# A change to a kernel

A Trainium2 kernel in Tile. Each change is traced through the code before it is run; then its result is given, and at the end why.

## The inputs

The reference program's inputs, by name, type and shape:

~~~text
L0_attn_x: float32 [16, 256, 128]
L0_attn_W_qkv: float32 [128, 384]
L0_attn_ln_gamma: float32 [8]
L0_attn_ln_beta: float32 [8]
L0_attn_W_proj: float32 [128, 128]
L0_attn_b_proj: float32 [128]
L0_ffn_Wqkv: float32 [6, 128, 3072]
L0_ffn_q_scale: float32 [6, 64]
L0_ffn_k_scale: float32 [6, 64]
L0_ffn_Wo: float32 [6, 1024, 128]
L0_ffn_ln_g: float32 [6, 128]
L0_ffn_ln_b: float32 [6, 128]
L0_ffn_W1: float32 [6, 128, 682]
L0_ffn_b1: float32 [6, 682]
L0_ffn_W2: float32 [6, 341, 128]
L0_ffn_b2: float32 [6, 128]
~~~

## The kernel

This version passes the check below. Lines that stand in the diff are not repeated here, as marked.

~~~python
from contextlib import ExitStack
import numpy as np
import concourse.bass as bass
import concourse.tile as tile
from concourse import mybir
from concourse.masks import make_identity
from concourse._compat import with_exitstack
F32 = mybir.dt.float32
FR = mybir.dt.float32r
HP = mybir.dt.float16
BF = mybir.dt.bfloat16
AF = mybir.ActivationFunctionType
ALU = mybir.AluOpType
AX = mybir.AxisListType
# ... lines 15 to 20 stand in the diff
H = 16
EPS = 1e-5
QPRE = 2.0
# ... lines 24 to 30 stand in the diff
    tc: tile.TileContext,
    x_in,
    w0,
    g0,
    be0,
    wp0,
    bp0,
    wqkv,
    qsc,
    ksc,
    wo,
    lng,
    lnb,
    w1,
    b1,
    w2,
# ... lines 47 to 52 stand in the diff
):
    nc = tc.nc
    V, S, G, T = nc.vector, nc.scalar, nc.gpsimd, nc.tensor
# ... lines 56 to 65 stand in the diff
    V.tensor_copy(identb, ident)
    onesm = const.tile([128, 128], F32, name="onesm")
    G.memset(onesm, 1.0 / 128.0)
    epst = const.tile([128, 1], F32, name="epst")
    G.memset(epst, EPS)
    maskf = const.tile([128, 3, 96], F32, name="maskf")
# ... lines 72 to 77 stand in the diff
    dma(gkt, gk)
    xg = [const.tile([128, GB, 2, 4, 32], F32, name=f"xg{g}") for g in range(NG)]
    r1d = [dpool.tile([128, 1024], F32, name=f"r1d{g}") for g in range(NG)]
    S.preload_act_table_set("natural_log_exp_and_others")
    def first_attention(pool):
        w0r = pool.tile([128, 384], F32, name="w0r", bufs=1)
        dma(w0r, w0)
        w0hl = pool.tile([128, 2, 384], FR, name="w0hl", bufs=1)
        V.tensor_copy(w0hl[:, 0], w0r)
        V.tensor_tensor(w0hl[:, 1], w0r, w0hl[:, 0].bitcast(F32), ALU.subtract)
        wp = pool.tile([128, 2, 128], F32, name="wp", bufs=1)
        for c in range(2):
            dma(wp[c * 64 : c * 64 + 64], wp0)
        gam = pool.tile([128, 8], F32, name="gam", bufs=1)
        bet = pool.tile([128, 8], F32, name="bet", bufs=1)
        bpt = pool.tile([128, 1], F32, name="bpt", bufs=1)
        selt = pool.tile([128, 4], F32, name="selt", bufs=1)
        dma(gam, g0.partition_broadcast(128))
        dma(bet, be0.partition_broadcast(128))
        dma(bpt, bp0.rearrange("(c o) -> c o", o=1))
        dma(selt, sel4)
        v0 = [pool.tile([128, 2, 8, 18], HP, name=f"v0_{t}", bufs=1) for t in range(8)]
        for t in range(8):
            G.memset(v0[t][:, 0, :, 16:18], 1.0)
# ... lines 102 to 111 stand in the diff
            V.tensor_scalar(mu, mu, 1.0 / 128.0, None, ALU.mult)
            xc = pool.tile([128, 8, 128], F32, name="xc0")
            V.tensor_tensor(xc, xt, mu.unsqueeze(2).to_broadcast([128, 8, 128]), ALU.subtract)
            sq = pool.tile([128, 2048], F32, name="sq0", bufs=1)
            S.activation(sq[:, 0:1024], xc.rearrange("p a b -> p (a b)"), AF.Square)
            rs = pool.tile([128, 8], F32, name="rs")
            V.tensor_reduce(rs, sq[:, 0:1024].rearrange("p (a b) -> p a b", a=8), AX.X, ALU.add)
            S.activation(rs, rs, AF.Ln, bias=epst, scale=1.0 / 128.0)
            S.activation(rs, rs, AF.Exp, scale=-0.5)
            V.tensor_tensor(xc, xc, rs.unsqueeze(2).to_broadcast([128, 8, 128]), ALU.mult)
            xnt = pool.tile([128, 2, 8, 128], FR, name="xnt")
            xgf = xg[g].rearrange("p b j s t -> p (b j) (s t)")
            for hb in range(2):
                pt = psm.tile([128, 4, 128], F32, name="pm")
                for t in range(4):
                    T.transpose(pt[:, t], xc[:, hb * 4 + t], ident)
                S.copy(xnt[:, 0, hb * 4 : hb * 4 + 4], pt)
                V.tensor_tensor(
                    xnt[:, 1, hb * 4 : hb * 4 + 4], pt, xnt[:, 0, hb * 4 : hb * 4 + 4].bitcast(F32), ALU.subtract
                )
                pt = psm.tile([128, 4, 128], F32, name="pm")
                for t in range(4):
                    T.transpose(pt[:, t], xt[:, hb * 4 + t], ident)
                S.copy(xgf[:, hb * 4 : hb * 4 + 4], pt)
            qk = pool.tile([128, 8, 256], F32, name="qk")
            for t in range(8):
                pq = psp.tile([128, 512], F32, name="pp")
                for n, (a, b) in enumerate(((0, 0), (0, 1), (1, 0))):
                    T.matmul(pq[:, 0:384], xnt[:, a, t], w0hl[:, b], start=(n == 0), stop=(n == 2))
                S.copy(qk[:, t], pq[:, 0:256])
                pv = pq[:, 256:384].rearrange("p (m e) -> p m e", m=8)
                S.activation(v0[t][:, 0, :, 0:16], pv, AF.Copy, scale=VPRE)
                V.scalar_tensor_tensor(v0[t][:, 1, :, 0:16], pv, VPRE, v0[t][:, 0, :, 0:16], ALU.mult, ALU.subtract)
            qk3 = qk.rearrange("p t (h d) -> p (t h) d", d=8)
            sm = pool.tile([128, 256], F32, name="sm")
            V.tensor_reduce(sm, qk3, AX.X, ALU.add)
            V.tensor_scalar(sm, sm, 0.125, None, ALU.mult)
            V.tensor_tensor(qk3, qk3, sm.unsqueeze(2).to_broadcast([128, 256, 8]), ALU.subtract)
            sq = pool.tile([128, 2048], F32, name="sq0", bufs=1)
            S.activation(sq, qk.rearrange("p t f -> p (t f)"), AF.Square)
            V.tensor_reduce(sm, sq.rearrange("p (a b) -> p a b", b=8), AX.X, ALU.add)
            S.activation(sm, sm, AF.Ln, bias=epst, scale=0.125)
            S.activation(sm, sm, AF.Exp, scale=-0.5)
            V.tensor_tensor(qk3, qk3, sm.unsqueeze(2).to_broadcast([128, 256, 8]), ALU.mult)
            G.tensor_tensor(qk3, qk3, gam.unsqueeze(1).to_broadcast([128, 256, 8]), ALU.mult)
            G.tensor_tensor(qk3, qk3, bet.unsqueeze(1).to_broadcast([128, 256, 8]), ALU.add)
            qm = pool.tile([128, 2, 16, 2, 64], F32, name="qm", bufs=1)
            kt0 = pool.tile([128, 16, 64], F32, name="kt0", bufs=1)
            for hb in range(2):
                pt = psm.tile([128, 4, 128], F32, name="pm")
                for t in range(4):
                    T.transpose(pt[:, t], qk[:, hb * 4 + t, 0:128], ident)
                for m in range(4):
                    S.activation(
                        qm[:, m // 2, hb * 8 : hb * 8 + 8, m % 2],
                        pt.rearrange("p t (c q) -> p (t c) q", c=2),
                        AF.Copy,
                        scale=selt[:, m : m + 1],
                    )
                pt = psm.tile([128, 4, 128], F32, name="pm")
                for t in range(4):
                    T.transpose(pt[:, t], qk[:, hb * 4 + t, 128:256], ident)
                V.tensor_copy(kt0[:, hb * 8 : hb * 8 + 8], pt.rearrange("p t (c q) -> p (t c) q", c=2))
            for tp in range(4):
                phl = [pool.tile([128, 2, 8, 2, 64], HP, name=f"phl0{n}") for n in range(2)]
                for gg in range(4):
                    r = 32 * gg
                    ps = pss.tile([128, 2, 4, 64], F32, name="ps")
                    for mm in range(2):
                        for c4 in range(4):
                            ch = 4 * tp + c4
                            T.matmul(
                                ps[:, mm, c4],
                                qm[r : r + 32, mm, ch].rearrange("p v q -> p (v q)"),
                                kt0[r : r + 32, ch],
                                start=True,
                                stop=True,
                            )
                    nm = pool.tile([128, 2, 4], F32, name="nm0")
                    V.tensor_reduce(nm, ps, AX.X, ALU.max, negate=True)
                    pf = pool.tile([128, 2, 4, 64], F32, name="pf0")
                    for mm in range(2):
                        for c4 in range(4):
                            S.activation(pf[:, mm, c4], ps[:, mm, c4], AF.Exp, bias=nm[:, mm, c4 : c4 + 1])
                    for n in range(2):
                        ph = phl[n][:, 0, gg * 2 : gg * 2 + 2]
                        pfn = pf[:, :, 2 * n : 2 * n + 2]
                        V.tensor_copy(ph, pfn)
                        G.tensor_tensor(phl[n][:, 1, gg * 2 : gg * 2 + 2], pfn, ph, ALU.subtract)
                for n in range(2):
                    t = 2 * tp + n
                    pt0 = pool.tile([128, 16, 128], HP, name="pt0")
                    nc.sync.dma_start_transpose(pt0, phl[n].rearrange("p l m c k -> p (l m c k)"))
                    o0 = pool.tile([128, 2, 8, 8], F32, name="o0")
                    for c in range(2):
                        r = 64 * c
                        po = pso.tile([128, 8, 18], F32, name="po")
                        for gm in range(8):
                            for q, (a, b) in enumerate(((0, 0), (0, 1), (1, 0))):
                                T.matmul(
                                    po[:, gm],
                                    pt0[r : r + 64, a * 8 + gm],
                                    v0[t][r : r + 64, b, gm],
                                    start=(q == 0),
                                    stop=(q == 2),
                                )
                        rc = pool.tile([128, 8], F32, name="rc0")
                        V.reciprocal(rc, po[:, :, 16])
                        for hp in range(2):
                            r = 64 * hp
                            V.tensor_tensor(
                                o0[r : r + 64, c],
                                po[r : r + 64, :, hp * 8 : hp * 8 + 8],
                                rc[r : r + 64].unsqueeze(2).to_broadcast([64, 8, 8]),
                                ALU.mult,
                            )
                    pt = psm.tile([128, 512], F32, name="pm")
                    T.transpose(pt[:, 0:128], o0.rearrange("p c a b -> p (c a b)"), ident)
                    ot0 = pool.tile([128, 128], F32, name="ot0")
                    S.copy(ot0, pt[:, 0:128])
                    for c in range(2):
                        py = psm.tile([128, 512], F32, name="pm")
                        for hp in range(2):
                            T.matmul(
                                py[:, 0:64],
                                wp[c * 64 : c * 64 + 64, hp],
                                ot0[c * 64 : c * 64 + 64, hp * 64 : hp * 64 + 64],
                                start=(hp == 0),
                                stop=(hp == 1),
                            )
                        y0 = pool.tile([128, 64], F32, name="y0")
                        S.activation(y0, py[:, 0:64], AF.Identity, bias=bpt, scale=1.0 / VPRE)
                        xv = xgf[:, t, c * 64 : c * 64 + 64]
                        V.tensor_tensor(xv, xv, y0, ALU.add)
            dma(r1d[g], xg[g].rearrange("p b j s t -> p (b j s t)"))
            layernorm_d(pool, xg[g].rearrange("p b j s t -> p (b j s t)"), xg[g].rearrange("p b j s t -> p (b j s t)"))
# ... lines 248 to 295 stand in the diff
                for hf in range(2):
                    a, b = hf * 32, 32 - hf * 32
# ... lines 298 to 417 stand in the diff
                    maskb[:, kind : kind + 1].to_broadcast([128, 4, 96]),
# ... lines 419 to 519 stand in the diff
                )
            return pm
        for k in range(2):
# ... lines 523 to 565 stand in the diff
    half = np.arange(0, 64, 2, dtype=f)
    inv_freq = (f(1.0) / np.power(f(10000.0), (half / f(64)).astype(f))).astype(f)
    t = np.arange(256, dtype=f)
    ang = (t[:, None] * inv_freq[None, :]).astype(f)
    cos = np.cos(ang.astype(np.float64))
    sin = np.sin(ang.astype(np.float64))
    base = ((half + f(0.4 * 64)) / f(1.4 * 64)).astype(f).astype(np.float64)
    power = ((t - 128) / 16).astype(np.float64)
# ... lines 574 to 580 stand in the diff
        for s in range(2):
            m = scale[rows] * fr * QPRE if s == 0 else KPRE / (scale[rows] * fr)
            tabs[:, s, pt, 0] = np.concatenate([cos[rows] * m, cos[rows] * m], -1)
# ... lines 584 to 605 stand in the diff
    "L0_attn_ln_gamma",
    "L0_attn_ln_beta",
    "L0_attn_W_proj",
    "L0_attn_b_proj",
    "L0_ffn_Wqkv",
    "L0_ffn_q_scale",
    "L0_ffn_k_scale",
    "L0_ffn_Wo",
    "L0_ffn_ln_g",
    "L0_ffn_ln_b",
    "L0_ffn_W1",
    "L0_ffn_b1",
    "L0_ffn_W2",
    "L0_ffn_b2",
]
_OUTS = [((16, 256, 128), "float32")]
def kernel(**inputs):
    import concourse.bacc as _bacc
    from concourse.bass_utils import run_bass_kernel_spmd as _run
    nc = _bacc.Bacc("TRN2", target_bir_lowering=False, num_devices=1)
    arrays, args = {}, []
    def add(name, a):
        a = np.ascontiguousarray(a)
        arrays[name] = a
        args.append(nc.dram_tensor(name, a.shape, mybir.dt.from_np(a.dtype), kind="ExternalInput").ap())
    for name in _INS:
        a = np.asarray(inputs[name])
        if name == "L0_attn_W_proj":
            a = a.reshape(8, 2, 8, 128).transpose(0, 2, 1, 3).reshape(64, 2, 128)
        if name == "L0_ffn_Wo":
            a = a.reshape(DEPTH, 4, 2, 2, 64, 128).transpose(0, 2, 4, 1, 3, 5).reshape(DEPTH, 128, 8, 128)
        add(f"in_{name}_dram", a)
    for name, a in _constants().items():
        add(f"const_{name}_dram", a)
# ... lines 640 to 646 stand in the diff
    return got[0]
~~~

## The check

Each version is built for the chip and then run in the instruction-level simulator with its race detector on. The run must end, and the outputs must be finite and agree with the reference within bounds. A version can fail by a data race, a semaphore race, a deadlock, NaN or inf, wrong values, a read of memory that it has not written, or a refusal by the build. The simulator fills memory that was never written with NaN and refuses most reads of bytes that still belong to an earlier tile. Tile gives a tile its slot at its first write; tiles of one tag take their slots in the order in which the code first writes them, while other ready work may be reordered; a deadlock over slots is found when the kernel is built.

## Change 1, to the kernel above

~~~diff
--- before.py
+++ after.py
@@ -15,6 +15,11 @@
 PSUM = bass.MemoryType.PSUM
 DEPTH = 6
 LAYERS = 6
+WB = 2
+NV = 3
+LAG_S, LAG_A, LAG_W = 1, 2, 3
+OFF_S, OFF_A, OFF_W, OFF_F = 0.2, 0.4, 0.5, 0.3
+ACCUM = ((), ())
 NB = 16
 NG = 4
 GB = 4
@@ -24,7 +29,6 @@
 KPRE = 4.0
 VPRE = 16.0
 WOPRE = 64.0
-SLOT = (0, 1, 3, 2)
 @with_exitstack
 def kernel_body(
     ctx: ExitStack,
@@ -47,6 +51,7 @@
     b2,
     tabs,
     masks,
+    maskt,
     gk,
     sel4,
     out,
@@ -56,10 +61,12 @@
     dma = nc.sync.dma_start
     const = ctx.enter_context(tc.tile_pool(name="const", bufs=1))
     dpool = ctx.enter_context(tc.tile_pool(name="dram", bufs=1, space=bass.MemoryType.DRAM))
-    psp = ctx.enter_context(tc.tile_pool(name="psp", bufs=3, space=PSUM))
-    pss = ctx.enter_context(tc.tile_pool(name="pss", bufs=2, space=PSUM))
+    psp = ctx.enter_context(tc.tile_pool(name="psp", bufs=2, space=PSUM))
+    pss = ctx.enter_context(tc.tile_pool(name="pss", bufs=1, space=PSUM))
+    psa = ctx.enter_context(tc.tile_pool(name="psa", bufs=2, space=PSUM))
     pso = ctx.enter_context(tc.tile_pool(name="pso", bufs=1, space=PSUM))
-    psm = ctx.enter_context(tc.tile_pool(name="psm", bufs=2, space=PSUM))
+    psw = ctx.enter_context(tc.tile_pool(name="psw", bufs=1, space=PSUM))
+    psm = ctx.enter_context(tc.tile_pool(name="psm", bufs=1, space=PSUM))
     ident = const.tile([128, 128], F32, name="ident")
     make_identity(nc, ident)
     identb = const.tile([128, 128], BF, name="identb")
@@ -72,6 +79,12 @@
     dma(maskf, masks)
     maskb = const.tile([128, 3, 96], BF, name="maskb")
     V.tensor_copy(maskb, maskf)
+    masktf = const.tile([128, 2, 64], F32, name="masktf")
+    dma(masktf, maskt)
+    masktb = const.tile([128, 2, 64], BF, name="masktb")
+    V.tensor_copy(masktb, masktf)
+    identh = const.tile([16, 16], HP, name="identh")
+    V.tensor_copy(identh, ident[0:16, 0:16])
     tab = const.tile([128, 2, 2, 2, 64], F32, name="tab")
     dma(tab, tabs)
     gkt = const.tile([128, 1], F32, name="gkt")
@@ -102,10 +115,10 @@
             G.memset(v0[t][:, 1, :, 16:18], 0.0)
         for g in range(NG):
             xt = pool.tile([128, 8, 128], F32, name="xt")
-            for p0, t0, n in ((0, 0, 64), (64, 96, 32), (96, 64, 32)):
+            for s in range(4):
                 dma(
-                    xt[p0 : p0 + n],
-                    x_in[GB * g : GB * g + GB].rearrange("b (j t) c -> t (b j) c", j=2)[t0 : t0 + n],
+                    xt[32 * s : 32 * s + 32],
+                    x_in[GB * g : GB * g + GB].rearrange("b (j t) c -> t (b j) c", j=2)[96 - 32 * s : 128 - 32 * s],
                 )
             mu = pool.tile([128, 8], F32, name="mu")
             V.tensor_reduce(mu, xt, AX.X, ALU.add)
@@ -248,48 +261,43 @@
     def layernorm_d(pool, dst, src):
         for hb in range(2):
             cols = slice(hb * 512, hb * 512 + 512)
-            pm = psm.tile([128, 512], F32, name="pm")
-            T.matmul(pm, onesm, src[:, cols], start=True, stop=True)
-            xc = pool.tile([128, 512], F32, name="ln_xc")
-            V.tensor_tensor(xc, src[:, cols], pm, ALU.subtract)
-            sq = pool.tile([128, 512], F32, name="ln_sq")
-            S.activation(sq, xc, AF.Square)
-            pm = psm.tile([128, 512], F32, name="pm")
-            T.matmul(pm, onesm, sq, start=True, stop=True)
-            S.activation(sq, pm, AF.Ln, bias=epst)
-            S.activation(sq, sq, AF.Exp, scale=-0.5)
-            V.tensor_tensor(dst[:, cols], xc, sq, ALU.mult)
+            layernorm_half(pool, dst[:, cols], src[:, cols])
+    def layernorm_half(pool, dst, src):
+        pm = psm.tile([128, 512], F32, name="pm")
+        T.matmul(pm, onesm, src, start=True, stop=True)
+        V.tensor_tensor(dst, src, pm, ALU.subtract)
+        sq = pool.tile([128, 512], F32, name="ln_sq", bufs=1)
+        S.activation(sq, dst, AF.Square)
+        pm = psm.tile([128, 512], F32, name="pm")
+        T.matmul(pm, onesm, sq, start=True, stop=True)
+        S.activation(sq, pm, AF.Ln, bias=epst)
+        S.activation(sq, sq, AF.Exp, scale=-0.5)
+        V.tensor_tensor(dst, dst, sq, ALU.mult)
     with tc.tile_pool(name="fa", bufs=2) as fa:
         first_attention(fa)
     wpool = ctx.enter_context(tc.tile_pool(name="wpool", bufs=1))
-    work = ctx.enter_context(tc.tile_pool(name="work", bufs=2))
-    w1raw = wpool.tile([128, 2, 384], F32, name="w1raw")
-    G.memset(w1raw, 0.0)
+    work = ctx.enter_context(tc.tile_pool(name="work", bufs=WB))
     w2t = wpool.tile([128, 3, 128], F32, name="w2t")
     G.memset(w2t, 0.0)
     b1t = wpool.tile([128, 2, 3], F32, name="b1t")
     G.memset(b1t, 0.0)
-    phls = [[wpool.tile([128, 2, 8, 128], HP, name=f"phl{c}{n}") for n in range(2)] for c in range(2)]
-    for c in range(2):
-        for n in range(2):
-            G.memset(phls[c][n], 0.0)
-    vhls = [wpool.tile([128, 2, H, 65], HP, name=f"vhl{n}") for n in range(3)]
-    for n in range(3):
-        G.memset(vhls[n][:, 0, :, 64:65], 1.0)
-        G.memset(vhls[n][:, 1, :, 64:65], 0.0)
-    def load_layer(i):
-        L = {}
-        L["wqkv"] = []
-        for n in range(6):
-            raw = work.tile([128, 512], F32, name="wraw")
-            dma(raw, wqkv[i][:, n * 512 : n * 512 + 512])
-            hl = wpool.tile([128, 2, 512], FR, name=f"wqkv{n}")
-            V.tensor_copy(hl[:, 0], raw)
-            G.tensor_tensor(hl[:, 1], raw, hl[:, 0].bitcast(F32), ALU.subtract)
-            L["wqkv"].append(hl)
-        tq = wpool.tile([128, 2, 2, 2, 64], F32, name="tq")
+    w1hl = wpool.tile([128, 2, 2, 384], FR, name="w1hl")
+    wohl = wpool.tile([128, 2, 8, 128], HP, name="wohl")
+    vec = wpool.tile([128, 3], F32, name="vec")
+    wq = [wpool.tile([128, 2, 512], FR, name=f"wqkv{n}") for n in range(6)]
+    vbs = [wpool.tile([128, H, 65], F32, name=f"vb{n}") for n in range(NV)]
+    for n in range(NV):
+        G.memset(vbs[n][:, :, 64:65], 1.0 / VPRE)
+    tqs = {}
+    def load_qkv(i, n):
+        raw = work.tile([128, 512], F32, name="wraw", bufs=2)
+        dma(raw, wqkv[i][:, n * 512 : n * 512 + 512])
+        V.tensor_copy(wq[n][:, 0], raw)
+        G.tensor_tensor(wq[n][:, 1], raw, wq[n][:, 0].bitcast(F32), ALU.subtract)
+    def load_tq(i):
+        tq = work.tile([128, 2, 2, 2, 64], F32, name="tq", bufs=2)
         for s, src in ((0, qsc), (1, ksc)):
-            rep = work.tile([128, 64], F32, name="srep")
+            rep = work.tile([128, 64], F32, name="srep", bufs=1)
             dma(rep, src[i].partition_broadcast(128))
             for pt in range(2):
                 V.tensor_tensor(tq[:, s, pt, 0], tab[:, s, pt, 0], rep, ALU.mult)
@@ -298,120 +306,143 @@
                     V.tensor_tensor(
                         tq[:, s, pt, 1, a : a + 32], tab[:, s, pt, 1, a : a + 32], rep[:, b : b + 32], ALU.mult
                     )
-        L["tq"] = tq
-        L["wo"] = wpool.tile([128, 2, 8, 128], HP, name="wohl")
+        tqs[i] = tq
+    def load_wo(i):
         for hb in range(2):
-            rawf = work.tile([128, 4, 128], F32, name="wraw")
+            rawf = work.tile([128, 4, 128], F32, name="wraw", bufs=2)
             dma(rawf, wo[i][:, hb * 4 : hb * 4 + 4])
-            S.activation(L["wo"][:, 0, hb * 4 : hb * 4 + 4], rawf, AF.Copy, scale=WOPRE)
+            S.activation(wohl[:, 0, hb * 4 : hb * 4 + 4], rawf, AF.Copy, scale=WOPRE)
             V.scalar_tensor_tensor(
-                L["wo"][:, 1, hb * 4 : hb * 4 + 4], rawf, WOPRE, L["wo"][:, 0, hb * 4 : hb * 4 + 4], ALU.mult, ALU.subtract
+                wohl[:, 1, hb * 4 : hb * 4 + 4], rawf, WOPRE, wohl[:, 0, hb * 4 : hb * 4 + 4], ALU.mult, ALU.subtract
             )
-        dma(w1raw[:, :, 0:341], w1[i].rearrange("c (t f) -> c t f", t=2))
-        L["w1"] = wpool.tile([128, 2, 2, 384], FR, name="w1hl")
-        V.tensor_copy(L["w1"][:, 0], w1raw)
-        G.tensor_tensor(L["w1"][:, 1], w1raw, L["w1"][:, 0].bitcast(F32), ALU.subtract)
+    def load_w1(i):
+        for t in range(2):
+            raw = work.tile([128, 512], F32, name="wraw", bufs=2)
+            G.memset(raw[:, 341:384], 0.0)
+            dma(raw[:, 0:341], w1[i][:, t * 341 : t * 341 + 341])
+            V.tensor_copy(w1hl[:, 0, t], raw[:, 0:384])
+            G.tensor_tensor(w1hl[:, 1, t], raw[:, 0:384], w1hl[:, 0, t].bitcast(F32), ALU.subtract)
+    def load_w2(i):
         for n, (a, k) in enumerate(((0, 128), (128, 128), (256, 85))):
             dma(w2t[0:k, n], w2[i][a : a + k])
             for t in range(2):
                 dma(b1t[0:k, t, n : n + 1], b1[i][t * 341 + a : t * 341 + a + k].rearrange("(f o) -> f o", o=1))
-        L["vec"] = wpool.tile([128, 3], F32, name="vec")
         for n, src in enumerate((lng, lnb, b2)):
-            dma(L["vec"][:, n : n + 1], src[i].rearrange("(f o) -> f o", o=1))
-        return L
-    def build_xs(g):
-        xs = work.tile([128, GB, 2, 4, 32], F32, name="xs", bufs=1)
-        x = xg[g]
-        V.tensor_copy(xs[0:64], x[0:64])
-        V.tensor_copy(xs[64:128, :, :, :, 1:32], x[64:128, :, :, :, 0:31])
-        for d, s in ((1, 0), (3, 1), (2, 3)):
-            V.tensor_copy(xs[64:128, :, :, d, 0:1], x[64:128, :, :, s, 31:32])
-        V.tensor_copy(xs[64:128, :, 1, 0, 0:1], x[64:128, :, 0, 2, 31:32])
-        V.memset(xs[64:128, :, 0, 0, 0:1], 0.0)
-        return xs
-    def attn_group(L, g):
-        xs = build_xs(g)
-        xhl = work.tile([128, 2, GB * 2, 128], FR, name="xhl", bufs=1)
-        xf = xs.rearrange("p b j s t -> p (b j) (s t)")
-        V.tensor_copy(xhl[:, 0], xf)
-        V.tensor_tensor(xhl[:, 1], xf, xhl[:, 0].bitcast(F32), ALU.subtract)
-        for b in range(GB):
-            prev = None
-            for j in range(2):
-                prev = attn_tile(L, g, b, j, xhl, prev)
-    cnt = [0]
-    def attn_tile(L, g, b, j, xhl, prev):
-        tt = b * 2 + j
-        idx = cnt[0]
-        cnt[0] += 1
-        qt = work.tile([128, H, 128], HP, name="qt")
-        kat = work.tile([128, H, 128], HP, name="kat")
-        kbt = work.tile([128, H // 2, 128], HP, name="kbt")
-        for s in range(2):
+            dma(vec[:, n : n + 1], src[i].rearrange("(f o) -> f o", o=1))
+    def shifted(xs, x):
+        S.copy(xs[0:64], x[0:64])
+        S.copy(xs[64:128, :, :, :, 1:32], x[64:128, :, :, :, 0:31])
+        V.tensor_copy(xs[64:128, :, :, 0:3, 0:1], x[64:128, :, :, 1:4, 31:32])
+        V.tensor_copy(xs[64:128, :, 1, 3, 0:1], x[64:128, :, 0, 0, 31:32])
+        V.memset(xs[64:128, :, 0, 3, 0:1], 0.0)
+    tiles = {}
+    class Tl:
+        pass
+    def stage_x(t):
+        i, r = divmod(t, 32)
+        g, r = divmod(r, 8)
+        b, j = divmod(r, 2)
+        d = tiles[t] = Tl()
+        d.t, d.i, d.g, d.b, d.j = t, i, g, b, j
+        if j == 0:
+            xs = work.tile([128, 1, 2, 4, 32], F32, name="xsa")
+            shifted(xs, xg[g][:, b : b + 1])
+            xhl = work.tile([128, 2, 2, 128], FR, name="xhl", bufs=3)
+            xb = xs.rearrange("p b j s t -> p (b j) (s t)")
+            V.tensor_copy(xhl[:, 0], xb)
+            V.tensor_tensor(xhl[:, 1], xb, xhl[:, 0].bitcast(F32), ALU.subtract)
+            d.xhl = xhl
+        else:
+            d.xhl = tiles[t - 1].xhl
+    def project(d, n):
+        pp = psp.tile([128, 512], F32, name="pp")
+        for q, (a, c) in enumerate(((0, 0), (0, 1), (1, 0))):
+            T.matmul(pp, d.xhl[:, a, d.j], wq[n][:, c], start=(q == 0), stop=(q == 2))
+        if d.t % 32 == 31 and d.i + 1 < LAYERS:
+            load_qkv(d.i + 1, n)
+        return pp
+    def stage_p(t):
+        d = tiles[t]
+        tq = tqs[d.i]
+        d.qt = work.tile([128, H, 128], HP, name="qt", bufs=3)
+        d.kat = work.tile([128, H, 160], HP, name="kat", bufs=3)
+        d.kbt = work.tile([128, H // 2, 160], HP, name="kbt", bufs=3)
+        for s in (1, 0):
+            r = work.tile([128, 16], F32, name="r", bufs=3)
+            mcs = []
             for hb in range(2):
-                w = L["wqkv"][2 * s + hb]
-                pp = psp.tile([128, 512], F32, name="pp")
-                for n, (a, c) in enumerate(((0, 0), (0, 1), (1, 0))):
-                    T.matmul(pp, xhl[:, a, tt], w[:, c], start=(n == 0), stop=(n == 2))
+                pp = project(d, 2 * s + hb)
                 p3 = pp.rearrange("p (h d) -> p h d", d=64)
                 p4 = pp.rearrange("p (h f d) -> p h f d", f=2, d=32)
-                sq = work.tile([128, 8, 64], F32, name="sq")
-                S.activation(sq, p3, AF.Square)
-                mc = work.tile([128, 8, 64], F32, name="mc")
-                ms = work.tile([128, 8, 2, 32], F32, name="ms")
-                tq = L["tq"]
-                V.tensor_tensor(mc, p3, tq[:, s, j, 0].unsqueeze(1).to_broadcast([128, 8, 64]), ALU.mult)
+                mc = work.tile([128, 8, 64], F32, name="mc", bufs=4)
+                ms = work.tile([128, 8, 2, 32], F32, name="ms", bufs=2)
+                V.tensor_tensor(mc, p3, tq[:, s, d.j, 0].unsqueeze(1).to_broadcast([128, 8, 64]), ALU.mult)
                 V.tensor_tensor(
                     ms,
                     p4[:, :, ::-1, :],
-                    tq[:, s, j, 1].rearrange("p (o f d) -> p o f d", o=1, f=2).to_broadcast([128, 8, 2, 32]),
+                    tq[:, s, d.j, 1].rearrange("p (o f d) -> p o f d", o=1, f=2).to_broadcast([128, 8, 2, 32]),
                     ALU.mult,
                 )
-                r = work.tile([128, 8], F32, name="r")
-                V.tensor_reduce(r, sq, AX.X, ALU.add)
-                V.tensor_scalar(r, r, 1e-24, None, ALU.max)
-                S.activation(r, r, AF.Ln)
-                S.activation(r, r, AF.Exp, scale=-0.5)
+                sq = work.tile([128, 8, 64], F32, name="sq")
+                if hb in ACCUM[s]:
+                    for h in range(8):
+                        S.activation(sq[:, h], p3[:, h], AF.Square, accum_out=r[:, hb * 8 + h : hb * 8 + h + 1])
+                else:
+                    S.activation(sq, p3, AF.Square)
+                    V.tensor_reduce(r[:, hb * 8 : hb * 8 + 8], sq, AX.X, ALU.add)
                 G.tensor_tensor(mc, mc, ms.rearrange("p h f d -> p h (f d)"), ALU.add)
-                G.tensor_tensor(mc, mc, r.unsqueeze(2).to_broadcast([128, 8, 64]), ALU.mult)
+                mcs.append(mc)
+                if hb == 0:
+                    yield
+            V.tensor_scalar(r, r, 1e-24, None, ALU.max)
+            S.activation(r, r, AF.Ln)
+            S.activation(r, r, AF.Exp, scale=-0.5)
+            for hb in range(2):
+                mc = mcs[hb]
+                rb = r[:, hb * 8 : hb * 8 + 8]
+                G.tensor_tensor(mc, mc, rb.unsqueeze(2).to_broadcast([128, 8, 64]), ALU.mult)
                 if s == 0:
                     hl = work.tile([128, 4, 4, 64], HP, name="qhl")
                     m4 = mc.rearrange("p (m a) d -> p m a d", a=2)
                     S.copy(hl[:, :, 0:4:3], m4)
                     G.tensor_tensor(hl[:, :, 1:3], m4, hl[:, :, 0:4:3], ALU.subtract)
-                    nc.sync.dma_start_transpose(qt[:, hb * 8 : hb * 8 + 8], hl.rearrange("p m a d -> p (m a d)"))
+                    nc.sync.dma_start_transpose(d.qt[:, hb * 8 : hb * 8 + 8], hl.rearrange("p m a d -> p (m a d)"))
                 else:
                     ka = work.tile([128, 8, 2, 64], HP, name="ka")
                     kb = work.tile([128, 8, 64], HP, name="kb")
                     S.copy(ka[:, :, 0], mc)
                     G.tensor_tensor(kb, mc, ka[:, :, 0], ALU.subtract)
                     V.tensor_copy(ka[:, :, 1], ka[:, :, 0])
-                    nc.sync.dma_start_transpose(kat[:, hb * 8 : hb * 8 + 8], ka.rearrange("p h a d -> p (h a d)"))
-                    nc.sync.dma_start_transpose(kbt[:, hb * 4 : hb * 4 + 4], kb.rearrange("p h d -> p (h d)"))
-        vhl = vhls[idx % 3]
+                    nc.sync.dma_start_transpose(
+                        d.kat[:, hb * 8 : hb * 8 + 8, 0:128], ka.rearrange("p h a d -> p (h a d)")
+                    )
+                    nc.sync.dma_start_transpose(d.kbt[:, hb * 4 : hb * 4 + 4, 0:128], kb.rearrange("p h d -> p (h d)"))
+            yield
+        d.vb = vbs[t % NV]
         for hb in range(2):
-            w = L["wqkv"][4 + hb]
-            pp = psp.tile([128, 512], F32, name="pp")
-            for n, (a, c) in enumerate(((0, 0), (0, 1), (1, 0))):
-                T.matmul(pp, xhl[:, a, tt], w[:, c], start=(n == 0), stop=(n == 2))
-            p3 = pp.rearrange("p (h d) -> p h d", d=64)
-            vh = vhl[:, 0, hb * 8 : hb * 8 + 8, 0:64]
-            S.activation(vh, p3, AF.Copy, scale=VPRE)
-            V.scalar_tensor_tensor(vhl[:, 1, hb * 8 : hb * 8 + 8, 0:64], p3, VPRE, vh, ALU.mult, ALU.subtract)
-        nxt = None
-        if j == 0:
-            kpa = work.tile([128, H, 32], HP, name="kpa")
-            kpb = work.tile([128, H // 2, 32], HP, name="kpb")
-            V.tensor_scalar(kpa, kat[:, :, 64:96], gkt, None, ALU.mult)
-            V.tensor_scalar(kpb, kbt[:, :, 64:96], gkt, None, ALU.mult)
-            nxt = (kpa, kpb, vhl)
-        ohl = work.tile([128, 2, 2, 8, 64], HP, name="ohl", bufs=1)
-        for c in range(2):
-            phl = phls[c][idx % 2]
-            lo = 32 * c
+            pp = project(d, 4 + hb)
+            S.copy(d.vb[:, hb * 8 : hb * 8 + 8, 0:64], pp.rearrange("p (h d) -> p h d", d=64))
+            if hb:
+                d.va = work.tile([128, H, 65], F32, name="va", bufs=3)
+                dma(d.va[0:64], d.vb[64:128])
+                if d.j:
+                    p = tiles[t - 1]
+                    dma(d.va[64:96], p.vb[0:32])
+                    V.tensor_scalar(d.kat[:, :, 128:160], p.kat[:, :, 0:32], gkt, None, ALU.mult)
+                    V.tensor_scalar(d.kbt[:, :, 128:160], p.kbt[:, :, 0:32], gkt, None, ALU.mult)
+            yield
+    def spans(d, u):
+        if u == 0:
+            return 0, 96
+        return 64, (96 if d.j else 64)
+    def stage_s(t):
+        d = tiles[t]
+        nm = work.tile([128, 2, 8], F32, name="nm", bufs=3)
+        for u in range(2):
+            k0, kn = spans(d, u)
             for mb in range(2):
                 ps = pss.tile([128, 4, 96], F32, name="ps")
-                kind = 2 if c else j
+                kind = 0 if u == 0 else 1 + d.j
                 T.matmul(
                     ps,
                     identb,
@@ -419,101 +450,139 @@
                     start=True,
                     stop=False,
                 )
-                for half in range(2):
-                    for m in range(4):
-                        for a in range(2):
-                            h = mb * 8 + m * 2 + a
-                            r0, r1 = (64 * a, 64 * a + 64) if half else (0, 128)
-                            kt = kbt[r0:r1, h // 2] if half else kat[:, h]
-                            if c == 0:
-                                pieces = [(0, 64, kt[:, 0:64])]
-                                if j:
-                                    kp = prev[1][r0:r1, h // 2] if half else prev[0][:, h]
-                                    pieces.append((64, 32, kp))
-                            else:
-                                pieces = [(0, 96, kt[:, 32:128])]
-                            for n, (o, w, rhs) in enumerate(pieces):
-                                T.matmul(
-                                    ps[64 * a : 64 * a + 64, m, o : o + w],
-                                    qt[r0:r1, h, c * 64 : c * 64 + 64],
-                                    rhs,
-                                    start=False,
-                                    stop=(half == 1 and m == 3 and n == len(pieces) - 1),
-                                )
-                nm = work.tile([128, 4], F32, name="nm")
-                V.tensor_reduce(nm, ps, AX.X, ALU.max, negate=True)
-                pf = work.tile([128, 4, 96], F32, name="pf")
-                for m in range(4):
-                    S.activation(pf[:, m], ps[:, m], AF.Exp, bias=nm[:, m : m + 1])
-                ph = phl[:, 0, mb * 4 : mb * 4 + 4, lo : lo + 96]
-                V.tensor_copy(ph, pf)
-                V.tensor_tensor(phl[:, 1, mb * 4 : mb * 4 + 4, lo : lo + 96], pf, ph, ALU.subtract)
-            ptt = work.tile([128, 2, 8, 128], HP, name="ptt")
-            nc.sync.dma_start_transpose(
-                ptt.rearrange("p l m q -> p (l m) q"), phl.rearrange("p l m k -> p (l m k)")
-            )
-            for mb in range(2):
-                po = pso.tile([128, 4, 65], F32, name="po")
                 for m in range(4):
                     for a in range(2):
-                        mm = mb * 4 + m
-                        h = mm * 2 + a
-                        parts = [(0, 128, vhl)]
-                        if c == 0:
-                            parts = [(0, 64, vhl)]
-                            if j:
-                                parts.append((64, 32, prev[2]))
-                        seq = [(p, l, e) for p in parts for (l, e) in ((0, 0), (0, 1), (1, 0))]
-                        for n, ((k0, kn, vv), l, e) in enumerate(seq):
-                            T.matmul(
-                                po[64 * a : 64 * a + 64, m],
-                                ptt[k0 : k0 + kn, l, mm, 64 * a : 64 * a + 64],
-                                vv[k0 : k0 + kn, e, h],
-                                start=(n == 0),
-                                stop=(n == len(seq) - 1),
-                            )
-                rc = work.tile([128, 4], F32, name="rc")
-                V.reciprocal(rc, po[:, :, 64])
-                of = work.tile([128, 4, 64], F32, name="of")
-                V.tensor_tensor(of, po[:, :, 0:64], rc.unsqueeze(2).to_broadcast([128, 4, 64]), ALU.mult)
-                oh = ohl[:, 0, c, mb * 4 : mb * 4 + 4]
-                S.copy(oh, of)
-                V.tensor_tensor(ohl[:, 1, c, mb * 4 : mb * 4 + 4], of, oh, ALU.subtract)
-        ot = work.tile([128, 2, 2, 4, 128], HP, name="ot")
-        nc.sync.dma_start_transpose(
-            ot.rearrange("p l c m q -> p (l c m) q"), ohl.rearrange("p l c m d -> p (l c m d)")
-        )
-        py = psm.tile([128, 512], F32, name="pm")
+                        h = mb * 8 + m * 2 + a
+                        r0 = 64 * a
+                        T.matmul(
+                            ps[r0 : r0 + 64, m, 0:kn],
+                            d.qt[r0 : r0 + 64, h, u * 64 : u * 64 + 64],
+                            d.kat[r0 : r0 + 64, h, k0 : k0 + kn],
+                            start=False,
+                            stop=(m == 3),
+                        )
+                V.tensor_reduce(nm[:, u, mb * 4 : mb * 4 + 4], ps, AX.X, ALU.max, negate=True)
+                yield
+        pm = pss.tile([16, 128], F32, name="ps")
+        T.transpose(pm, nm.rearrange("p c m -> p (c m)"), ident)
+        d.mt = work.tile([16, 128], HP, name="mt", bufs=3)
+        S.copy(d.mt, pm)
+        yield
+    def stage_a(t):
+        d = tiles[t]
+        ohl = work.tile([128, 2, 2, 8, 64], HP, name="ohl", bufs=2)
+        pts = {}
+        def scores(u, a):
+            k0, rows = spans(d, u)
+            if a == 0:
+                pts[u] = work.tile([96, 2, 8, 64], F32, name="pt", bufs=2)
+            r0 = 64 * a
+            pa = psa.tile([96, 8, 64], F32, name="pa")
+            T.matmul(
+                pa[:rows],
+                identb[:rows, :rows],
+                masktb[:rows, u : u + 1].to_broadcast([rows, 8, 64]),
+                start=True,
+                stop=False,
+            )
+            for m in range(8):
+                T.matmul(
+                    pa[:rows, m],
+                    identh[:, u * 8 + m : u * 8 + m + 1].to_broadcast([16, rows]),
+                    d.mt[:, r0 : r0 + 64],
+                    start=False,
+                    stop=False,
+                )
+            for half in range(2):
+                ra, rb = (r0, r0 + 64) if half else (0, 128)
+                for m in range(8):
+                    h = 2 * m + a
+                    k = d.kbt[ra:rb, m] if half else d.kat[:, h]
+                    T.matmul(
+                        pa[:rows, m],
+                        k[:, k0 : k0 + rows],
+                        d.qt[ra:rb, h, u * 64 : u * 64 + 64],
+                        start=False,
+                        stop=(half == 1 and m == 7),
+                    )
+            S.activation(pts[u][:rows, a], pa[:rows], AF.Exp)
+        def values(u, mb):
+            _, rows = spans(d, u)
+            vv = d.va if u else d.vb
+            po = pso.tile([128, 4, 65], F32, name="po")
+            for m in range(4):
+                for a in range(2):
+                    mm = mb * 4 + m
+                    T.matmul(
+                        po[64 * a : 64 * a + 64, m],
+                        pts[u][:rows, a, mm],
+                        vv[:rows, mm * 2 + a],
+                        start=True,
+                        stop=True,
+                    )
+            rc = work.tile([128, 4], F32, name="rc", bufs=4)
+            V.reciprocal(rc, po[:, :, 64])
+            of = work.tile([128, 4, 64], F32, name="of", bufs=2)
+            V.tensor_tensor(of, po[:, :, 0:64], rc.unsqueeze(2).to_broadcast([128, 4, 64]), ALU.mult)
+            oh = ohl[:, 0, u, mb * 4 : mb * 4 + 4]
+            S.copy(oh, of)
+            V.tensor_tensor(ohl[:, 1, u, mb * 4 : mb * 4 + 4], of, oh, ALU.subtract)
+        for f, *p in (
+            (scores, 0, 0),
+            (scores, 0, 1),
+            (scores, 1, 0),
+            (values, 0, 0),
+            (scores, 1, 1),
+            (values, 0, 1),
+            (values, 1, 0),
+            (values, 1, 1),
+        ):
+            f(*p)
+            if (f, *p) == (values, 1, 1):
+                d.ot = work.tile([128, 2, 2, 4, 128], HP, name="ot", bufs=1)
+                nc.sync.dma_start_transpose(
+                    d.ot.rearrange("p l c m q -> p (l c m) q"), ohl.rearrange("p l c m d -> p (l c m d)")
+                )
+            yield
+    def stage_w(t):
+        d = tiles[t]
+        py = psw.tile([128, 512], F32, name="pw")
         n = 0
         for pq in range(4):
             for hp in range(2):
                 for l, e in ((0, 0), (0, 1), (1, 0)):
                     T.matmul(
                         py[:, 0:128].rearrange("p (c q) -> p c q", c=2),
-                        L["wo"][:, e, pq * 2 + hp],
-                        ot[:, l, :, pq, hp * 64 : hp * 64 + 64],
+                        wohl[:, e, pq * 2 + hp],
+                        d.ot[:, l, :, pq, hp * 64 : hp * 64 + 64],
                         start=(n == 0),
                         stop=(n == 23),
                     )
                     n += 1
-        xv = xg[g][:, b, j].rearrange("p s t -> p (s t)")
+        xv = xg[d.g][:, d.b, d.j].rearrange("p s t -> p (s t)")
         V.scalar_tensor_tensor(xv, py[:, 0:128], 1.0 / (VPRE * WOPRE), xv, ALU.mult, ALU.add)
-        return nxt
-    def ffn_group(L, g):
-        xs = build_xs(g)
-        xf = xs.rearrange("p b j s t -> p (b j s t)")
-        layernorm_d(work, xf, xf)
-        V.tensor_scalar(xf, xf, L["vec"][:, 0:1], L["vec"][:, 1:2], ALU.mult, ALU.add)
+        if t % 32 == 31 and d.i + 1 < LAYERS:
+            load_wo(d.i + 1)
+        yield
+    def stage_f(i, g):
         xhl = work.tile([128, 2, 1024], FR, name="xnhl", bufs=1)
-        V.tensor_copy(xhl[:, 0], xf)
-        G.tensor_tensor(xhl[:, 1], xf, xhl[:, 0].bitcast(F32), ALU.subtract)
         gt = work.tile([128, 3, 1024], F32, name="gt", bufs=1)
+        for k in range(2):
+            cols = slice(k * 512, k * 512 + 512)
+            xs = work.tile([128, 2, 2, 4, 32], F32, name="xsf")
+            shifted(xs, xg[g][:, 2 * k : 2 * k + 2])
+            xf = xs.rearrange("p b j s t -> p (b j s t)")
+            layernorm_half(work, xf, xf)
+            V.tensor_scalar(xf, xf, vec[:, 0:1], vec[:, 1:2], ALU.mult, ALU.add)
+            V.tensor_copy(xhl[:, 0, cols], xf)
+            G.tensor_tensor(xhl[:, 1, cols], xf, xhl[:, 0, cols].bitcast(F32), ALU.subtract)
+            yield
         def proj(t, n, k):
             pm = psm.tile([128, 512], F32, name="pm")
             for q, (a, c) in enumerate(((0, 0), (0, 1), (1, 0))):
                 T.matmul(
                     pm,
-                    L["w1"][:, c, t, n * 128 : n * 128 + 128],
+                    w1hl[:, c, t, n * 128 : n * 128 + 128],
                     xhl[:, a, k * 512 : k * 512 + 512],
                     start=(q == 0),
                     stop=(q == 2),
@@ -523,43 +592,85 @@
             for n in range(3):
                 pm = proj(1, n, k)
                 S.activation(gt[:, n, k * 512 : k * 512 + 512], pm, AF.Identity, bias=b1t[:, 1, n : n + 1])
+                if n < 2 or k < 1:
+                    yield
         gf = gt.rearrange("p n t -> p (n t)")
         gi = S.activation(gf, gf, AF.Gelu)
         with tc.issue_after(gi.ins):
             S.preload_act_table_set("natural_log_exp_and_others")
+        yield
         for k in range(2):
             for n in range(3):
                 pm = proj(0, n, k)
                 gv = gt[:, n, k * 512 : k * 512 + 512]
                 V.scalar_tensor_tensor(gv, pm, b1t[:, 0, n : n + 1], gv, ALU.add, ALU.mult)
+                yield
+        if g == NG - 1 and i + 1 < LAYERS:
+            load_w1(i + 1)
         xo = xg[g].rearrange("p b j s t -> p (b j s t)")
         for k in range(2):
             pm = psm.tile([128, 512], F32, name="pm")
             for n in range(3):
                 T.matmul(pm, w2t[:, n], gt[:, n, k * 512 : k * 512 + 512], start=(n == 0), stop=(n == 2))
             xv = xo[:, k * 512 : k * 512 + 512]
-            V.scalar_tensor_tensor(xv, pm, L["vec"][:, 2:3], xv, ALU.add, ALU.add)
-    for i in range(LAYERS):
-        L = load_layer(i)
-        for g in range(NG):
-            attn_group(L, g)
-            ffn_group(L, g)
+            V.scalar_tensor_tensor(xv, pm, vec[:, 2:3], xv, ALU.add, ALU.add)
+            if k and g == NG - 1 and i + 1 < LAYERS:
+                load_w2(i + 1)
+            yield
+    def merge(parts):
+        todo = []
+        for off, n, gen in parts:
+            for c in range(n):
+                todo.append(((c + off) / n, len(todo), gen))
+        for _, _, gen in sorted(todo, key=lambda e: e[:2]):
+            next(gen, None)
+    total = LAYERS * 32
+    if LAYERS:
+        for n in range(6):
+            load_qkv(0, n)
+        load_tq(0)
+        load_wo(0)
+        load_w1(0)
+        load_w2(0)
+    ffn = None
+    for t in range(total + LAG_W + 10 if LAYERS else 0):
+        if t == 0:
+            stage_x(0)
+        if t + 1 < total:
+            if (t + 1) % 32 == 0:
+                load_tq((t + 1) // 32)
+            stage_x(t + 1)
+        parts = []
+        if t < total:
+            parts.append((0.0, 6, stage_p(t)))
+        if 0 <= t - LAG_S < total:
+            parts.append((OFF_S, 5, stage_s(t - LAG_S)))
+        if 0 <= t - LAG_A < total:
+            parts.append((OFF_A, 8, stage_a(t - LAG_A)))
+        if 0 <= t - LAG_W < total:
+            parts.append((OFF_W, 1, stage_w(t - LAG_W)))
+        f = t - LAG_W - 8
+        if f >= 0 and f % 8 == 0:
+            ffn = stage_f(f // 32, f // 8 % 4)
+        if ffn:
+            parts.append((OFF_F, 2, ffn))
+        merge(parts)
     for g in range(NG):
-        r1 = work.tile([128, 1024], F32, name="xs", bufs=1)
+        r1 = work.tile([128, 1024], F32, name="ot", bufs=1)
         dma(r1, r1d[g])
         xo = xg[g].rearrange("p b j s t -> p (b j s t)")
         V.tensor_tensor(r1, r1, xo, ALU.add)
-        yt = work.tile([128, 8, 128], F32, name="xhl", bufs=1)
+        yt = work.tile([128, 8, 128], F32, name="pt")
         for hb in range(2):
             pm = psm.tile([128, 4, 128], F32, name="pm")
             for t in range(4):
                 c0 = (hb * 4 + t) * 128
                 T.transpose(pm[:, t], r1[:, c0 : c0 + 128], ident)
             S.copy(yt[:, hb * 4 : hb * 4 + 4], pm)
-        for p0, t0, n in ((0, 0, 64), (64, 96, 32), (96, 64, 32)):
+        for s in range(4):
             dma(
-                out[GB * g : GB * g + GB].rearrange("b (j t) c -> t (b j) c", j=2)[t0 : t0 + n],
-                yt[p0 : p0 + n],
+                out[GB * g : GB * g + GB].rearrange("b (j t) c -> t (b j) c", j=2)[96 - 32 * s : 128 - 32 * s],
+                yt[32 * s : 32 * s + 32],
             )
 def _constants():
     f = np.float32
@@ -574,7 +685,7 @@
     scale = base[None, :] ** power[:, None]
     e = np.rint(4 * np.log2(base))
     tabs = np.zeros((128, 2, 2, 2, 64), f)
-    order = np.concatenate([np.arange(0, 64), np.arange(96, 128), np.arange(64, 96)])
+    order = np.concatenate([np.arange(32 * w, 32 * w + 32) for w in (3, 2, 1, 0)])
     for pt in range(2):
         rows = pt * 128 + order
         fr = 2.0 ** (e if pt == 0 else -e)
@@ -584,22 +695,21 @@
             tabs[:, s, pt, 1] = np.concatenate([-sin[rows] * m, sin[rows] * m], -1)
     gk = np.tile((2.0 ** (2 * e)).astype(f), 4)[:, None]
     masks = np.zeros((128, 3, 96), f)
+    maskt = np.zeros((128, 2, 64), f)
     for kind in range(3):
-        for r in range(128):
-            q = r % 64
-            if kind < 2:
-                qt = q
-                keys = list(range(64)) + list(range(-32, 0))
-            else:
-                qt = 96 + q if q < 32 else 64 + q - 32
-                keys = list(range(32, 64)) + list(range(96, 128)) + list(range(64, 96))
-            for n, kk in enumerate(keys):
-                ok = qt - 32 <= kk <= qt and not (kind == 0 and kk < 0)
-                masks[r, kind, n] = 0.0 if ok else -1e30
+        u = min(kind, 1)
+        qq = order[u * 64 : u * 64 + 64]
+        kk = order[0:96] if u == 0 else np.concatenate([order[64:128], np.arange(-32, 0)])
+        ok = (qq[:, None] - 32 <= kk[None, :]) & (kk[None, :] <= qq[:, None])
+        if kind == 1:
+            ok &= kk[None, :] >= 0
+        masks[:, kind] = np.tile(np.where(ok, 0.0, -1e30), (2, 1))
+        if kind != 1:
+            maskt[0:96, u] = np.where(ok, 0.0, -1e30).T
     sel4 = np.zeros((128, 4), f)
     for p in range(128):
         sel4[p, (p // 8) % 4] = 1.0
-    return {"tabs": tabs, "masks": masks, "gk": gk, "sel4": sel4}
+    return {"tabs": tabs, "masks": masks, "maskt": maskt, "gk": gk, "sel4": sel4}
 _INS = [
     "L0_attn_x",
     "L0_attn_W_qkv",
@@ -640,7 +750,7 @@
     for i, (shape, dtype) in enumerate(_OUTS):
         dt = mybir.dt.from_np(np.dtype(dtype))
         args.append(nc.dram_tensor(f"out_{i}_dram", shape, dt, kind="ExternalOutput").ap())
-    with tile.TileContext(nc) as tc:
+    with tile.TileContext(nc, schedule_with_timeline_sim=True) as tc:
         kernel_body(tc, *args)
     r = _run(nc, [arrays], core_ids=[0])
     got = tuple(r.results[0][f"out_{i}_dram"] for i in range(len(_OUTS)))
~~~

### Trace

1. Hunks in order.
- Constants `WB`, `NV`, lags, offsets added; `SLOT` removed; argument `maskt` added.
- PSUM pools: psp 2, pss 1, psa 2, pso 1, psw 1, psm 1.
- New constants `masktb` (BF), `identh` [16,16] (HP).
- `xt` load and final store: four 32-token blocks in reversed order; `order` follows.
- `layernorm_half` works in place in `dst`; `ln_sq` bufs=1.
- Weights become fixed tiles `wq`, `wohl`, `w1hl`, `vec`, reloaded piecewise.
- `stage_x/p/s/a/w/f` are generators interleaved by `merge`; tags qt, kat, kbt, va, mt (3), pt, ohl (2), ot (1).
- Masks rebuilt; `schedule_with_timeline_sim=True`.

2. PSUM banks: 2+1+2+1+1+1 = 8. Per partition `pa` is 8·64·4 = 2048 B, `ps` 1536 B, `po` 1040 B, `pw` 2048 B, and `pm` named "ps" shares the ps tag. One tag per pool, so all eight banks are used and none is exceeded.

3. SBUF per partition, in bytes.
- const: ident 512, identb 256, onesm 512, epst 32, maskf 1152, maskb 576, masktf 512, masktb 256, identh 32, tab 2048, gkt 32, xg 16384 = 22304.
- wpool: w2t 1536, b1t 32, w1hl 6144, wohl 4096, vec 32, wq 24576, vbs 12480 = 48896.
- work: wraw 4096, tq 4096, srep 256, xsa 2048, xhl 6144, qt 12288, kat 15360, kbt 7680, r 192, mc 8192, ms 4096, sq 4096, qhl 4096, ka 4096, kb 2048, va 12480, nm 192, mt 768, ohl 8192, pt 8192, rc 128, of 2048, ot 4096, xnhl 8192, gt 12288, xsf 4096, ln_sq 2048 = 141504.
- Total 212704. The Trainium skill, "SBUF — State Buffer", gives 224 KiB less 16 KiB of scratch, about 212,800 B. The margin is about 100 B with small tiles padded to 32 B: a fit, but a narrow one.

4. Yield counts against `merge`. `stage_p`: two per `s`, two for V = 6. `stage_s`: 4+1 = 5. `stage_a`: 8. `stage_w`: 1. `stage_f`: 2+5+1+6+2 = 16, which is 8 trips of 2. Work that must run (`load_wo`, `load_w2`, the `ot` transpose) stands before the last yield. The loop has 205 trips; the last FFN starts at f=184, t=195, and ends at t=202. At t=203, f=192 creates `stage_f(6, 0)`, and four `next` calls run: LayerNorm of `xg[0]` into `xsf`, `xnhl`, then three projections into `gt`. `xg` is only read, so the extra work changes no output.

5. Reload order. `load_qkv(i+1, n)` follows the last `project` use of `wq[n]` at tile 31. `load_wo` follows the last `stage_w` matmuls. The FFN of (i,3) runs t=32i+35..42; `load_w1` comes at 41 and `load_w2` at 42; FFN (i+1,0) begins at 43. `stage_x` of layer i+1 reads `xg[0]` at 32i+31, after FFN (i,0) ended at 32i+18, and `xg[3]` at 32i+55, after 42. Every reader sees its own layer's data.

6. Slot lives.
- `qt`, `kat`, `kbt`, `va`: tile t is last read in trip t+2, the slot is rewritten in trip t+3; three slots cover it.
- `vbs[t % 3]`: tile t+1 reads `p.vb[0:32]` in trip t+1, `values` in t+2, overwrite in t+3.
- `ot` with one slot: the transpose has key 7.4/8, `stage_w` of the earlier tile has key 0.5 in the same trip, so its reads are traced first.
- `pt`, `mc` (4), `tq` (2) turn over inside their readers' range. `gt` and `xnhl` are last read one trip before the next FFN. No cycle over slots appears.

7. Written before read. For j=0, `spans` gives (64, 64) for u=1, so `kat[..., 64:128]`, `kbt[..., 64:128]`, `va[:64]` and `pts[1][:64]` are read, all written. For j=1, columns 128:160 and `va[64:96]` come from the `if d.j` block in trip t, before `stage_s` in t+1. `raw[:, 341:384]` is memset in `load_w1`. Column 64 of `vbs` is memset once and copied with `va`. `shifted` fills t=0 of slots 0:3 from slots 1:4, and slot 3 from j=0 slot 0 or zero, which matches block order (3,2,1,0). `load_tq` runs before `stage_p` needs `tqs[d.i]`.

8. Is the maximum from `stage_s` adequate? Rows for a=0 contract partitions 0:64: hl slots are (hi0, lo0, lo1, hi1), so even heads hold hi in 0:64 and odd heads hold hi in 64:128, each against k-hi. The maximum is approximate and fp16, constant per query, and cancels in `po[:, :, 0:64] * rc`. `nm` index u·8+mb·4+m equals `identh` column `u * 8 + m` with h = 2m+a. The ones column 1/VPRE makes `of` = 16·o, undone by `1.0 / (VPRE * WOPRE)`. For u=1, j=0, `masktb` rows 0:64 of kind 2 equal those of kind 1. The arithmetic agrees.

9. Two row tiles in one bank in `stage_s`? With a=0, K=64 at rows 0:64 writes `ps[0:64]`; a=1, rows 64:128, writes `ps[64:128]`. Different row tiles, different quadrants of one bank. The Trainium skill, "PSUM — Partial Sum Buffer", measures the collision for row tiles writing one bank × quadrant, while its quoted guide forbids row tiles one bank outright. The removed half=1 loop had this same alternation, so it adds no new pattern, though the rule leaves some doubt. Each range follows the full 128-row mask matmul with `start=True`, which clears all four quadrants.

10. `scores` into `pa`. The sequence is mask (K=rows, 96 or 64, from partition 0), eight `identh` matmuls (K=16, rows 0:16), eight K=128, then eight K=64 at rows `r0`. All write the same quadrants of one bank. For a=1 the K=64 matmuls on rows 64:128 are separated from the low-row ones by eight full-array matmuls, which overlap both row ranges. For u=1, j=0 the mask matmul uses rows 0:64; the a=1 tail on rows 64:128 is the other tile of that mode, sixteen matmuls later with K=128 ones between. Whether that spacing counts as ordering, the Trainium skill does not say, beyond matmuls starting and ending in program order. This stays a possible conflict, not a certain one. The mask matmul sets bits on all 512 columns, so later ones add.

11. Operand legality. The `identh[...]to_broadcast([16, rows])` stationary operand has step 0 in the free dimension, inside the allowed column-step range. `values` multiplies F32 by F32 with K=96 from partition 0, writing quadrant pairs with separate `start=True` groups that never accumulate. `T.transpose(pm, nm, ident)` is fp32 to [16,128]. The transposing DMA destination `kat[:, .., 0:128]` has a head step of 320 B, a multiple of 32, and all transposes issue from `nc.sync`. GpSimd touches no PSUM. In-place `V.tensor_tensor(dst, src, pm)` overlaps exactly and has one PSUM input.

12. Weighing. No fault is certain. Possible, in order of meeting: the narrow SBUF margin or the strided transpose destination at build; then the mixed row ranges in `pa`; then tolerance. The riskiest new access is the a=1 tail of `scores` into `pa`, closed by the eight matmuls with `ra, rb = (0, 128)` that precede it. The forecast is a pass, with moderate confidence.

Verdict before the run: it passes the check (chance of passing: 57 in 100).

### Result

The version failed with a data race.

~~~text
PsumBankConflict: PSUM bank conflict (core 0): PE WRITE(pa_5430) and the earlier PE WRITE(pa_5430) both use PSUM bank 4, partitions 0-31, and nothing orders them: the earlier instruction is PE instruction #4319 and engine PE is only synchronized with PE instructions through #4276. PSUM collision: two Tensor Engine matmuls from different row tiles (stationary operands at SBUF partitions 0 and 64, tiling mode 64x64) write the same PSUM bank quadrant (partitions 0-63 and 0-63) without ordering. The PE array runs different row tiles of one tiling mode concurrently; on trn2 this is NRT error 1004 (PSUM_COLLISION) at 4 or more fp32 columns per matmul and silently wrong sums at 1-2 columns.
Prior Instruction I-5431 :  PE Matmult out=[dt.float32@pa_5430_set:[[512, 64], [1, 512]]] in=[dt.bfloat16@masktb_95_set+64:[[128, 64], [0, 8], [1, 64]], dt.bfloat16@identb_83_set:[[128, 64], [1, 64]]] start_tensor_calc=True stop_tensor_calc=False tile_size=(64, 64) tile_position=(0, 0) ldweights=False 
Current Instruction I-5448 :  PE Matmult out=[dt.float32@pa_5430_set:[[512, 64], [1, 64]]] in=[dt.float16@qt_4957_set+131264:[[2048, 64], [1, 64]], dt.float16@kbt_4959_set+81984:[[1280, 64], [1, 64]]] start_tensor_calc=False stop_tensor_calc=False tile_size=(64, 64) tile_position=(64, 0) ldweights=False 
~~~

## Trying a fix

Step 10 found this pair. I-5431 is the `masktb` matmul at `tile_position=(0, 0)`; I-5448 is the first `kbt` matmul at (64, 0), both with tile size (64, 64), into bank 4. The mask must use all 128 rows, leaving that tiling mode.

~~~diff
--- before.py
+++ after.py
@@ -481,6 +481,6 @@
             T.matmul(
                 pa[:rows],
-                identb[:rows, :rows],
-                masktb[:rows, u : u + 1].to_broadcast([rows, 8, 64]),
+                identb[:, :rows],
+                masktb[:, u : u + 1].to_broadcast([128, 8, 64]),
                 start=True,
                 stop=False,
~~~

The mask matmul becomes a full-row one, so no 64-row tile at partition 0 precedes the a=1 tail in its `pa`. `maskt` defines all 128 rows, and the identity's zeros cancel the extra finite ones, so values, shapes and space stay. The 16-row `identh` matmuls remain in another tiling mode, as in `scores(0, 1)`, which ran before the message. Later tiles may still hide a race or a tolerance miss; a pass is likelier. Chance of passing: 82 in 100.

The patched version passed the check.

The run confirms that a full-row mask matmul clears the reported race and stays within the value bounds in the simulator; the version was not run on a chip. The patch cures the fault, adds no wait and gives up no part of the change. The cause's "must use all 128 rows" is too strong: the u=0 mask has 96 rows and drew no report, so the slice `:96` is another likely, untested mend.

## Why change 1 failed

The Trainium skill, "PSUM — Partial Sum Buffer", leaves it to software to synchronise different row tiles that write one bank × quadrant. Before the change, the mask matmul took the full `identb`, and the K=64 score matmuls wrote separate halves of `ps`. Matmuls start and end in program order, yet different row tiles run concurrently; whether this pair overlaps on a chip is unsettled.

The trace in hindsight. Step 10 named the exact pair, then left it: "This stays a possible conflict, not a certain one." Step 12 called it "closed by the eight matmuls with `ra, rb = (0, 128)`". That assumed, unchecked, that intervening full-array matmuls count as synchronisation. The printed code has no wait between the two writes, and the shapes are fixed: every j=0 tile reaches `(scores, 1, 1)` with rows=64, first at tile 0. The page cited in step 9 leaves row-tile ordering to software, so the pair deserved ranking as a fault.

Other details of the trace were wrong and harmless. In step 1 `stage_x` is listed as a generator that `merge` interleaves, but it has no `yield` and the main loop calls it directly. In step 4 the four `next` calls from t=203 run two projections, not three. In step 5 `load_w1` runs at 32i+42, not 41, because the fourteenth call pauses at the `yield` before it. In step 6 `xnhl` is last read two trips before the next FFN, not one. In step 10 the a=1 tail starts seventeen matmuls after the mask matmul, with sixteen between. In step 11 `values` has K=64, not 96, for u=1, j=0.

The sums in step 3 recount correctly (212704 B). The SBUF margin, the strided transpose destination and step 9's different-quadrant pattern stand unchanged in the patched version and raised no failure in the simulator, and its values were within tolerance.

To carry over. When a change slices the contraction dimension of matmuls that accumulate into one PSUM tile, list K, M and start partition of each for every value the slice takes. Two matmuls of one tiling mode with different row starts, writing the same quadrants of a bank, are a conflict unless a wait that covers the earlier one or an explicit drain lies between them; the checker does not count intervening matmuls as one.
